# A change to a kernel

A Trainium2 kernel in raw Bass. Each change is traced through the code before it is run; then its result is given, and at the end why.

## The inputs

The reference program's inputs, by name, type and shape:

~~~text
L0_attn_x: float32 [2, 2048, 128]
L0_attn_Wq: float32 [8, 128, 128]
L0_attn_bq: float32 [8, 128]
L0_attn_Wk: float32 [8, 128, 128]
L0_attn_bk: float32 [8, 128]
L0_attn_Wv: float32 [8, 128, 128]
L0_attn_bv: float32 [8, 128]
L0_attn_Wo: float32 [8, 128, 128]
L0_attn_bo: float32 [8, 128]
L0_attn_ln1_s: float32 [8, 128]
L0_attn_ln1_b: float32 [8, 128]
L0_attn_Wf1: float32 [8, 128, 512]
L0_attn_bf1: float32 [8, 512]
L0_attn_Wf2: float32 [8, 512, 128]
L0_attn_bf2: float32 [8, 128]
L0_attn_ln2_s: float32 [8, 128]
L0_attn_ln2_b: float32 [8, 128]
L0_ffn_Wr: float32 [128, 8]
L0_ffn_W1: float32 [8, 128, 512]
L0_ffn_b1: float32 [8, 512]
L0_ffn_W2: float32 [8, 512, 128]
L0_ffn_b2: float32 [8, 128]
~~~

## The kernel

This version passes the check below. Parts that the changes do not touch are left out, as marked.

~~~python
import concourse.bass as bass
from concourse import mybir
from contextlib import ExitStack
L, D, F, E = 8, 128, 512, 8
T, P = 4096, 128
SEQ_TILES = 4
TS = 512
TILES = T // TS
STEPS = L * TILES
TT = T // P
MT = TT + E - 1
MTP = MT + 1
FC = F // P
EPS_LN, EPS_IN, EPS_Z = 1e-6, 1e-5, 1e-6
CQ, CK, CV, CF1 = 0, D, 2 * D, 3 * D
SCOLS = 3 * D + F
CO, CF2, CP = 0, D, D + F
BQ, BK, BV, BO, S1C, B1C, BF2, S2C, B2C, BF1 = range(10)
WCOLS = CP + 9 + FC
PAIRS = MTP // 2
MCOLS = 2 * F + FC
def build(nc, x, spack, wpack, wr, mpack, b2, out):
    f32, f32r, bf16, i32, u32 = mybir.dt.float32, mybir.dt.float32r, mybir.dt.bfloat16, mybir.dt.int32, mybir.dt.uint32
    ALU, ACT, AX = mybir.AluOpType, mybir.ActivationFunctionType, mybir.AxisListType
    ctx = ExitStack()
    with ctx:
        def sb(name, shape, dt=f32):
            return ctx.enter_context(nc.sbuf_tensor(name, shape, dt))
        def sem(name):
            return ctx.enter_context(nc.semaphore(name))
        xs = nc.dram_tensor("moe_in", (MTP * P, D), f32, kind="Internal").ap()
        ys = nc.dram_tensor("moe_out", (MTP * P, D), f32, kind="Internal").ap()
        x0 = sb("x0", [P, TT, D])
        xT = sb("xT", [P, T])
        w = sb("w", [P, 2, WCOLS])
        wst = sb("wst", [P, SCOLS])
        wh = sb("wh", [P, 2, SCOLS], f32r)
        wl = sb("wl", [P, 2, SCOLS], f32r)
        xh = sb("xh", [P, TS], f32r)
        xl = sb("xl", [P, TS], f32r)
        x1h = sb("x1h", [P, TS], f32r)
        x1l = sb("x1l", [P, TS], f32r)
        ident = sb("ident", [P, P])
        nil = sb("nil", [P, SCOLS])
        qz = sb("qz", [P, TILES, TS])
        mq = sb("mq", [P, 4, TS])
        kvz = sb("kvz", [P, 8, TS])
        kz, vz = kvz[:, 0:4, :], kvz[:, 4:8, :]
        xg = kvz[:, :, :].rearrange("p (t a) (b d) -> p (t a b) d", a=1, d=D)
# ... lines 50 to 56 stand in the diff
        x1 = sb("x1", [P, 2, TS])
        st = sb("st", [P, 2, 4, 6])
        ag = sb("ag", [P, 2, 4, 2])
        ve = sb("ve", [P, 2, 4])
        rstd = sb("rstd", [P, 2, 4])
        mhalf = sb("mhalf", [P, TT])
        kp = sb("kp", [P, TILES])
        kvp = sb("kvp", [P, TILES])
        ks = sb("ks", [P, 2, 6])
        nwo = sb("nwo", [P, 2, D])
# ... lines 67 to 72 left out
        wrs = sb("wrs", [P, E])
        rmx = sb("rmx", [P, TT])
        rd = sb("rd", [P, TT, E])
        re = sb("re", [P, TT, E])
        cand = sb("cand", [P, TT, E])
        cmx = sb("cmx", [P, TT])
        oh = sb("oh", [P, TT, E])
        ohb = sb("ohb", [P, TT, E], bf16)
        w8 = sb("w8", [P, E])
        psm = sb("psm", [P, TT])
        pmax = sb("pmax", [P, TT])
        tri = sb("tri", [P, P], bf16)
        onesb = sb("onesb", [P, P], bf16)
        tot = sb("tot", [P, TT, E])
        cum = sb("cum", [P, TT, E])
        onest = sb("onest", [P, TT])
        ntf = sb("ntf", [P, 4, E])
        nti = sb("nti", [P, 2, E], i32)
        slf = sb("slf", [P, TT])
        slot = sb("slot", [P, TT], u32)
        tix = sb("tix", [1, MTP])
        exf = sb("exf", [1, MTP])
        exi = sb("exi", [1, MTP], i32)
        ones_r = sb("ones_r", [1, P])
        wm = sb("wm", [P, 2, MCOLS])
        b2r = sb("b2r", [1, 2, D])
        mx = sb("mx", [P, 2, D])
        mxT = sb("mxT", [P, 2, D])
        mh = sb("mh", [P, 2, FC, P])
        my = sb("my", [P, 2, D])
        res = qz[:, 0:4, :].rearrange("p g (a d) -> p g a d", d=D)
        zero = nil[:, 0:TS]
        B = [ctx.enter_context(nc.psum_tensor(f"bank{i}", [P, TS], f32)) for i in range(8)]
        QKV, OB, O2, TOK, HB = B[0:2], B[2], B[3], B[4:6], B[6:8]
        in_x, in_w, in_r = [sem(f"in_x{i}") for i in range(4)], [sem(f"in_w{i}") for i in range(2)], sem("in_r")
        in_s, wh_d, wl_d, xh_d, xl_d, x1h_d, x1l_d = (sem(n) for n in ("in_s", "wh_d", "wl_d", "xh_d", "xl_d", "x1h_d", "x1l_d"))
        consts = sem("consts")
# ... lines 110 to 119 stand in the diff
        o_mm, o_gelu, h_mm, h_gelu, f2_mm, f2_gelu = (sem(n) for n in ("o_mm", "o_gelu", "h_mm", "h_gelu", "f2_mm", "f2_gelu"))
        y_d, tok_d, bn_d, ag_d, ve_d, rs_d, nrm_d, feat_d, xo_d = ([sem(f"{n}{i}") for i in (1, 2)] for n in
            ("y_d", "tok_d", "bn_d", "ag_d", "ve_d", "rs_d", "nrm_d", "feat_d", "xo_d"))
# ... lines 123 to 133 stand in the diff
            for j in range(LOOP.stop, STEPS + 2):
                step(j, lambda k: 0)
# ... lines 136 to 147 stand in the diff
        def lay(i):
            return i // TILES % 2
        def vec(i, c):
            return w[:, lay(i), CP + c:CP + c + 1]
        def seq(i):
            return i // SEQ_TILES % 2
        def nseq(i, n):
            return n(0.25) + i // SEQ_TILES + 1
        def wait_input(eng, a, n):
            if a >= TILES:
                eng.wait_ge(xo_d[1], n(1) + a - TILES + 1)
            else:
                eng.wait_ge(xT_d, a + 1)
            if a >= 1:
                eng.wait_ge(qkv_mm, n(3) + 3 * a)
        @block.sync
        def _(eng):
# ... lines 165 to 167 left out
            eng.dma_start(wrs[:, :], wr).then_inc(in_r, 16)
            eng.dma_start(wst[:, :], spack[0, :, :]).then_inc(in_s, 16)
# ... lines 170 to 172 left out
            xz = xs.rearrange("(p a) d -> p (a d)", p=P)
            for c in range(MTP * D // TS):
                eng.dma_start(xz[:, c * TS:(c + 1) * TS], zero).then_inc(zeroed, 16)
            def split_weights(m):
                eng.wait_ge(wl_d, m)
                eng.dma_start(wst[:, :], spack[bass.ds(m, 1), :, :].rearrange("l p c -> p (l c)")).then_inc(in_s, 16)
            def load_experts(row):
                for i in range(2):
                    ex = eng.value_load(exi[0:1, bass.ds(row + i, 1)], min_val=0, max_val=E - 1)
                    eng.dma_start(wm[:, i, :], mpack[bass.ds(ex, 1), :, :].rearrange("e p c -> p (e c)")).then_inc(m_w[i], 16)
# ... lines 183 to 191 stand in the diff
                if (j + 7) % TILES == 0 and (j + 7) // TILES < L:
                    m = (j + 7) // TILES
                    if m >= 2:
                        eng.wait_ge(xo_d[1], n(1) + j - 1)
# ... lines 196 to 206 stand in the diff
                eng.wait_ge(fin_r2, 4 * (g + 1))
                eng.dma_start(ov[g], res[:, g % 4, :, :]).then_inc(fin_st[g % 4], 16)
            for g in range(4):
                eng.wait_ge(fin_st[g], 16 * TILES // 4)
        @block.gpsimd
        def _(eng):
            eng.memset(nil[:, :], 0.0).then_inc(consts, 1)
            eng.memset(ident[:, :], 0.0).then_inc(consts, 1)
            eng.memset(mhalf[:, :], -0.5).then_inc(consts, 1)
            eng.memset(epst[:, :], EPS_LN).then_inc(consts, 1)
            eng.memset(one[:, :], 1.0).then_inc(consts, 1)
            eng.memset(onesb[:, :], 1.0).then_inc(consts, 1)
            eng.memset(onest[:, :], 1.0).then_inc(consts, 1)
            eng.memset(ones_r[:, :], 1.0).then_inc(consts, 1)
            eng.iota(w8[:, :], [[-1, E]], base=E, channel_multiplier=0, allow_small_or_imprecise_dtypes=True).then_inc(consts, 1)
            eng.iota(tix[:, :], [[1, MTP]], base=0, channel_multiplier=0, allow_small_or_imprecise_dtypes=True).then_inc(consts, 1)
            eng.wait_ge(consts, 10)
            eng.affine_select(out=ident[:, :], in_=ident[:, :], compare_op=ALU.not_equal, fill=1.0,
# ... lines 225 to 249 stand in the diff
                    norm_root(j - 2, 1, n)
                if ok(j):
                    norm_root(j, 0, n)
                if ok(a):
                    eng.wait_ge(xh_d, n(1) + a + 1)
                    eng.tensor_tensor(out=xl[:, :], in0=xT[:, tile_of(a)], in1=xh[:, :].bitcast(f32), op=ALU.subtract).then_inc(xl_d, 1)
                if ok(j):
                    eng.wait_ge(x1h_d, n(1) + j + 1)
# ... lines 258 to 282 stand in the diff
                    last.then_inc(m_h, 1)
                nc.scalar.preload_act_table_set("gelu_apprx_tanh_and_others")
            def step(j, n):
# ... lines 286 to 291 stand in the diff
                        eng.activation(hb[:, f, :], HB[f % 2][:, :], ACT.Gelu_apprx_tanh, bias=vec(j - 1, BF1 + f)).then_inc(h_gelu, 1)
                if ok(j - 2) and j % 2 == 0:
                    eng.wait_ge(feat_d[1], n(1) + j - 1)
                    eng.activation(xT[:, tile_of(j - 2)], OB[:, :], ACT.Identity, scale=vec(j - 2, S2C), bias=vec(j - 2, B2C)).then_inc(xo_d[1], 1)
                if ok(j + 6) and j % 2 == 0:
                    wait_input(eng, j + 6, n)
                    eng.activation(xh[:, :], xT[:, tile_of(j + 6)], ACT.Copy).then_inc(xh_d, 1)
                if j % 2:
                    window(j, n)
                if pair(j) is not None:
                    expert_gelus(pair(j), n)
# ... lines 303 to 311 left out
                if ok(a):
                    if a >= 4:
                        eng.wait_ge(KV_d, n(1) + a - 3)
                        eng.wait_ge(Q_d, n(1) + a - 3)
                    for c, (dst, b) in enumerate(((kz[:, a % 4, :], BK), (qz[:, a % TILES, :], BQ), (vz[:, a % 4, :], BV))):
                        if j % 2 == 0 or c == 2:
                            eng.wait_ge(qkv_mm, n(3) + 3 * a + c + 1)
                            if c == 2:
                                eng.wait_ge(qkv_ev, n(3) + 3 * a + 2)
                            eng.activation(dst, QKV[(3 * a + c) % 2][:, :], ACT.Identity, bias=vec(a, b)).then_inc(qkv_ev, 1)
            def window(j, n):
                ap = [a for a in (j + 4, j + 5) if ok(a)]
# ... lines 324 to 337 stand in the diff
                for g in sp:
                    eng.wait_ge(ln_d, n(1) + g + 1)
                    eng.activation(sz[:, g % 4, :], sz[:, g % 4, :], ACT.Exp, scale=-1.0).then_inc(s_d, 1)
                if ap or sp:
                    nc.scalar.preload_act_table_set("gelu_apprx_tanh_and_others")
            steps(eng, step)
        @block.vector
        def _(eng):
# ... lines 346 to 348 left out
            for t in range(TT):
                eng.wait_ge(st0_d, TT)
                last = eng.bn_aggr(ag0[:, t, :], st0[:, t, :])
            last.then_inc(ag0_d, 1)
            eng.wait_ge(rs0_d, 1)
            for t in range(TT):
                eng.tensor_scalar(xn[:, t, :], x0[:, t, :], ag0[:, t, 0:1], rs0[:, 1, t:t + 1],
                                  ALU.subtract, ALU.mult).then_inc(xn_d, 1)
            chain = [0]
            def link(ins):
                chain[0] += 1
# ... lines 360 to 401 stand in the diff
                    eng.tensor_tensor(out=ybuf[:, 0, :], in0=OB[:, :], in1=xT[:, tile_of(g)], op=ALU.add).then_inc(y_d[0], 1)
                else:
                    eng.wait_ge(f2_gelu, n(1) + g + 1)
                    eng.tensor_tensor(out=ybuf[:, 1, :], in0=O2[:, :], in1=x1[:, g % 2, :], op=ALU.add).then_inc(y_d[1], 1)
            def statistics(g, i, n):
                eng.wait_ge(tok_d[i], n(1) + g + 1)
                for c in range(4):
                    last = eng.bn_stats(st[:, i, c, :], TOK[i][:, c * P:(c + 1) * P])
                last.then_inc(bn_d[i], 1)
            def moments(g, i, n):
                eng.wait_ge(in_x[0], 16)
                eng.wait_ge(bn_d[i], n(1) + g + 1)
                for c in range(4):
                    last = eng.bn_aggr(ag[:, i, c, :], st[:, i, c, :])
                last.then_inc(ag_d[i], 1)
            def scale(g, i, n):
                eng.wait_ge(rs_d[i], n(1) + g + 1)
                for c in range(4):
# ... lines 420 to 427 stand in the diff
                eng.wait_ge(qkv_ev, n(3) + 3 * a + 3)
# ... lines 429 to 435 stand in the diff
                                         op0=ALU.add, op1=ALU.max).then_inc(Q_d, 1)
            def coefficients(a, n):
                s = seq(a)
                first = a % TILES - 3
                def nth(k):
                    return n(1.25) + 5 * (a // SEQ_TILES) + k
                eng.wait_ge(KV_d, n(1) + a + 1)
                eng.tensor_reduce(ks[:, s, 0:1], kp[:, first:first + 4], AX.X, ALU.add).then_inc(cchain, 1)
                eng.tensor_reduce(ks[:, s, 1:2], kvp[:, first:first + 4], AX.X, ALU.add).then_inc(cchain, 1)
                eng.wait_ge(cchain, nth(2))
                eng.tensor_scalar(ks[:, s, 2:3], ks[:, s, 0:1], 1.0 / EPS_Z, None, ALU.mult).then_inc(coef_d, 1)
                eng.tensor_scalar(ks[:, s, 3:4], ks[:, s, 0:1], 1e-30, None, ALU.max).then_inc(cchain, 1)
                eng.wait_ge(cchain, nth(3))
                eng.reciprocal(ks[:, s, 4:5], ks[:, s, 3:4]).then_inc(cchain, 1)
                eng.wait_ge(cchain, nth(4))
                eng.tensor_tensor(out=ks[:, s, 5:6], in0=ks[:, s, 1:2], in1=ks[:, s, 4:5], op=ALU.mult).then_inc(cchain, 1)
                eng.wait_ge(cchain, nth(5))
                eng.tensor_scalar(nwo[:, s, :], w[:, lay(a), CO:CO + D], ks[:, s, 5:6], -1.0, ALU.mult, ALU.mult).then_inc(nwo_d, 1)
            def step(j, n):
                a, p, g, b = j + 6, pair(j), j + 1, j + 4
                if ok(j - 2):
                    statistics(j - 2, 1, n)
                if ok(j):
                    add(j, 0, n)
                if ok(j - 2):
                    moments(j - 2, 1, n)
                if ok(j):
                    statistics(j, 0, n)
                    moments(j, 0, n)
# ... lines 465 to 471 stand in the diff
                        eng.wait_ge(feat_d[1], n(1) + j - 1)
                        eng.tensor_scalar(xT[:, tile_of(j - 2)], OB[:, :], vec(j - 2, S2C), vec(j - 2, B2C), ALU.mult, ALU.add).then_inc(xo_d[1], 1)
                    if ok(a):
                        wait_input(eng, a, n)
# ... lines 476 to 491 stand in the diff
                    eng.wait_ge(qkv_ev, n(3) + 3 * a)
# ... lines 493 to 507 stand in the diff
                    eng.tensor_scalar(bo2[:, seq(g):seq(g) + 1], QKV[(a + 1) % 2][:, 0:1], vec(g, BO), None, ALU.add).then_inc(bo_d, 1)
                if ok(j - 1):
                    add(j - 1, 1, n)
            steps(eng, step)
            for g in range(TILES):
                eng.wait_ge(fin_T, 4 * (g + 1))
                if g >= 4:
                    eng.wait_ge(fin_st[g % 4], 16)
                eng.tensor_tensor(out=res[:, g % 4, :, :], in0=B[g % 2][:, :].rearrange("p (a d) -> p a d", a=4),
                                  in1=x0[:, 4 * g:4 * g + 4, :], op=ALU.add).then_inc(fin_r1, 1)
                eng.wait_ge(fin_r1, g + 1)
                if g == 0:
                    eng.wait_ge(gathered, 16 * TT)
                for c in range(4):
                    t = 4 * g + c
                    eng.scalar_tensor_tensor(out=res[:, g % 4, c, :], in0=xg[:, t, :], scalar=pmax[:, t:t + 1],
                                             in1=res[:, g % 4, c, :], op0=ALU.mult, op1=ALU.add).then_inc(fin_r2, 1)
        @block.tensor
        def _(eng):
            eng.wait_ge(consts, 12)
            for g in range(TILES):
                eng.wait_ge(xn_d, 4 * (g + 1))
                if g >= 2:
# ... lines 531 to 545 stand in the diff
                eng.wait_ge(y_d[i], n(1) + g + 1)
                if g >= 1:
                    eng.wait_ge(nrm_d[i], n(1) + g)
                for c in range(4):
                    last = eng.transpose(TOK[i][:, c * P:(c + 1) * P], ybuf[:, i, c * P:(c + 1) * P], ident[:, :])
                last.then_inc(tok_d[i], 1)
            def to_features(g, i, n):
                eng.wait_ge(nrm_d[i], n(1) + g + 1)
                if i == 0 and g >= 2:
                    eng.wait_ge(xo_d[1], n(1) + g - 1)
                if i == 1 and g + 2 >= STEPS:
                    eng.wait_ge(xo_d[0], STEPS)
                    eng.wait_ge(xo_d[1], g)
                for c in range(4):
                    last = eng.transpose(OB[:, c * P:(c + 1) * P], nbuf[:, i, c * P:(c + 1) * P], ident[:, :])
                last.then_inc(feat_d[i], 1)
            def of_upper(out, i, c, high):
                eng.matmul(out, wh[:, lay(i), c:c + P], high, start=True, stop=False)
                eng.matmul(out, wl[:, lay(i), c:c + P], high, start=False, stop=False)
            def of_lower(out, i, c, low):
# ... lines 566 to 578 stand in the diff
                                          start=True, stop=True)
                    last.then_inc(m_f1, 1)
# ... lines 581 to 587 stand in the diff
                    last = eng.matmul(QKV[(a + 1) % 2][:, i * D:(i + 1) * D], ones_r[:, :], b2r[:, i, :], start=False, stop=True)
                last.then_inc(m_f2, 1)
            def project(a, n):
                def bank(c):
                    return QKV[(3 * a + c) % 2][:, :]
                if a % TILES == 0:
                    eng.wait_ge(in_w[lay(a)], n(1) + a // (2 * TILES) * 16 + 16)
                    eng.wait_ge(wl_d, n(0.125) + a // TILES + 1)
                eng.wait_ge(xh_d, n(1) + a + 1)
                for c in range(2):
                    if 3 * a + c >= 2:
                        eng.wait_ge(qkv_ev, n(3) + 3 * a + c - 1)
                    of_upper(bank(c), a, (CK, CQ)[c], xh[:, :])
                eng.wait_ge(xl_d, n(1) + a + 1)
                for c in range(2):
                    of_lower(bank(c), a, (CK, CQ)[c], xl[:, :]).then_inc(qkv_mm, 1)
                eng.wait_ge(qkv_ev, n(3) + 3 * a + 1)
                of_upper(bank(2), a, CV, xh[:, :])
                of_lower(bank(2), a, CV, xl[:, :]).then_inc(qkv_mm, 1)
# ... lines 607 to 615 left out
            def step(j, n):
                a, p, g = j + 6, pair(j), j - 1
                if ok(j):
                    eng.wait_ge(s_d, n(1) + j + 1)
                    if j % SEQ_TILES == 0:
# ... lines 621 to 624 left out
                    eng.matmul(OB[:, :], nwo[:, seq(j), :], sz[:, j % 4, :], start=True, stop=True).then_inc(o_mm, 1)
# ... lines 626 to 638 left out
                for f in range(FC):
# ... lines 640 to 644 left out
                                eng.wait_ge(h_gelu, n(4) + 4 * g + FC)
                            expert_up(p, n)
                    if ok(g):
                        eng.wait_ge(h_gelu, n(4) + 4 * g + f + 1)
                        last = eng.matmul(O2[:, :], W(g, CF2 + f * D), hb[:, f, :], start=(f == 0), stop=(f == FC - 1))
                        if f == FC - 1:
                            last.then_inc(f2_mm, 1)
                if ok(j):
# ... lines 653 to 659 stand in the diff
                if ok(j + 1) and (j + 1) % SEQ_TILES == 0:
# ... lines 661 to 666 stand in the diff
                if g >= 2:
                    eng.wait_ge(fin_r1, g - 1)
                for c in range(4):
                    eng.transpose(B[g % 2][:, c * P:(c + 1) * P], xT[:, g * TS + c * P:g * TS + (c + 1) * P], ident[:, :]).then_inc(fin_T, 1)
def kernel(**inputs):
    import numpy as np
    import concourse.bacc as bacc
    from concourse import mybir as mb
# ... lines 675 to 679 left out
    wf2 = at["Wf2"].reshape(L, FC, P, D).transpose(0, 2, 1, 3).reshape(L, P, FC * D)
    bf1 = at["bf1"].reshape(L, FC, P).transpose(0, 2, 1)
    spack = np.ascontiguousarray(np.concatenate([at["Wq"], at["Wk"], at["Wv"], at["Wf1"]], axis=2))
    wpack = np.ascontiguousarray(np.concatenate([at["Wo"], wf2, *vecs, bf1], axis=2))
    w2 = ff["W2"].reshape(E, FC, P, D).transpose(0, 2, 1, 3).reshape(E, P, FC * D)
    mpack = np.ascontiguousarray(np.concatenate([ff["W1"], w2, ff["b1"].reshape(E, FC, P).transpose(0, 2, 1)], axis=2))
    arrays = {"x": np.ascontiguousarray(at["x"]).reshape(T, D), "spack": spack, "wpack": wpack, "wr": np.ascontiguousarray(ff["Wr"]),
# ... lines 687 to 689 left out
    o = nc.dram_tensor("out", (T, D), mb.dt.float32, kind="ExternalOutput").ap()
    build(nc, *args, o)
    r = run(nc, [arrays], core_ids=[0])
    return r.results[0]["out"].reshape(2, T // 2, D)
~~~

## The check

Each version is built for the chip and then run in the instruction-level simulator with its race detector on. The run must end, and the outputs must be finite and agree with the reference within bounds. A version can fail by a data race, a semaphore race, a deadlock, NaN or inf, wrong values, a read of memory that it has not written, or a refusal by the build. The simulator fills memory that was never written with NaN and refuses most reads of bytes that still belong to an earlier tile.

## Change 1, to the kernel above

~~~diff
--- before.py
+++ after.py
@@ -50,7 +50,7 @@
         mk = sb("mk", [P, 4, TS])
         shx = sb("shx", [P, 8, TS])
         xn = shx[:, :, :].rearrange("p (t a) (b d) -> p (t a b) d", a=1, d=D)
-        sz = shx[:, 0:4, :]
+        sz = sb("sz", [P, 4, TS])
         hb = shx[:, 4:8, :]
         ybuf = sb("ybuf", [P, 2, TS])
         nbuf = sb("nbuf", [P, 2, TS])
@@ -110,10 +110,10 @@
         st0_d, ag0_d, ve0_d, rs0_d, xn_d = sem("st0_d"), sem("ag0_d"), sem("ve0_d"), sem("rs0_d"), sem("xn_d")
         xn_T, xT_d, logits_d, rchain, rexp = sem("xn_T"), sem("xT_d"), sem("logits_d"), sem("rchain"), sem("rexp")
         rdiff, onehot_d, counts_d, slots_d, expid_d = sem("rdiff"), sem("onehot_d"), sem("counts_d"), sem("slots_d"), sem("expid_d")
-        zeroed, scattered, gathered = sem("zeroed"), sem("scattered"), sem("gathered")
+        zeroed, scattered, gathered = sem("zeroed"), [sem(f"scattered{i}") for i in range(2)], sem("gathered")
         m_w = [sem(f"m_w{i}") for i in range(2)]
         m_T, m_xT, m_f1, m_h, m_f2, m_y, m_st = sem("m_T"), sem("m_xT"), sem("m_f1"), sem("m_h"), sem("m_f2"), sem("m_y"), sem("m_st")
-        qkv_mm, qkv_ev, min_d, exp_d = sem("qkv_mm"), sem("qkv_ev"), sem("min_d"), sem("exp_d")
+        qkv_mm, qkv_ev, min_d, exp_k, exp_q = (sem(n) for n in ("qkv_mm", "qkv_ev", "min_d", "exp_k", "exp_q"))
         K_d, KV_d, Q_d, cchain, coef_d, nwo_d, bo_mm, bo_d = (sem(n) for n in
             ("K_d", "KV_d", "Q_d", "cchain", "coef_d", "nwo_d", "bo_mm", "bo_d"))
         ln_d, s_d, eq_d = sem("ln_d"), sem("s_d"), sem("eq_d")
@@ -123,11 +123,13 @@
         fin_T, fin_r1, fin_r2, fin_st = sem("fin_T"), sem("fin_r1"), sem("fin_r2"), [sem(f"fin_st{i}") for i in range(4)]
         block = ctx.enter_context(nc.Block())
         LOOP = range(2, 50)
+        PSTEPS = (2, 4, 6, 8, 12, 14)
+        PTURN = len(PSTEPS)
         def steps(eng, step, first=-6):
             for j in range(first, LOOP.start):
                 step(j, lambda k: 0)
             with eng.Fori(0, len(LOOP) // 16, 1) as turn:
-                scaled = {k: eng.snap(turn * int(16 * k)) for k in (0.125, 0.25, 5 / 16, 1, 1.25, 2, 3, 4, 5, 15)}
+                scaled = {k: eng.snap(turn * int(16 * k)) for k in (0.125, 0.25, PTURN / 16, 1, 1.25, 2, 3, 4, 6, 18)}
                 n = scaled.get
                 for j in range(LOOP.start, LOOP.start + 16):
                     step(j, n)
@@ -136,12 +138,12 @@
         def ok(i):
             return 0 <= i < STEPS
         def pair(j):
-            if j == 0:
-                return 0
+            if j < LOOP.start:
+                return None
             if j < LOOP.stop:
                 k = (j - LOOP.start) % 16
-                return 1 + 5 * ((j - LOOP.start) // 16) + (0, 2, 6, 8, 12).index(k) if j > 0 and k in (0, 2, 6, 8, 12) else None
-            p = 1 + 5 * (len(LOOP) // 16) + (j - LOOP.stop) // 2
+                return PTURN * ((j - LOOP.start) // 16) + PSTEPS.index(k) if k in PSTEPS else None
+            p = PTURN * (len(LOOP) // 16) + (j - LOOP.stop) // 2
             return p if j % 2 == 0 and p < PAIRS else None
         def tile_of(i):
             return slice(i % TILES * TS, (i % TILES + 1) * TS)
@@ -183,9 +185,10 @@
                     eng.dma_start(b2r[0:1, i, :], b2[bass.ds(ex, 1), :]).then_inc(m_w[i], 16)
                     eng.dma_start(mx[:, i, :], xs[bass.ds((row + i) * P, P), :]).then_inc(m_w[i], 16)
             def step(j, n):
-                if j == -1:
+                if j == 2:
                     eng.wait_ge(expid_d, 1)
-                    eng.wait_ge(scattered, 16 * TT)
+                    for half in scattered:
+                        eng.wait_ge(half, 16 * TT // 2)
                     load_experts(0)
                 if j % TILES == TILES - 1 and 0 < (j + 9) // TILES < L:
                     split_weights(n(0.125) + (j + 9) // TILES)
@@ -196,11 +199,11 @@
                         eng.dma_start(w[:, m % 2, :], wpack[bass.ds(n(0.125) + m, 1), :, :].rearrange("l p c -> p (l c)")).then_inc(in_w[m % 2], 16)
                 p = pair(j)
                 if p is not None:
-                    eng.wait_ge(m_f2, n(5 / 16) + p + 1)
+                    eng.wait_ge(m_f2, n(PTURN / 16) + p + 1)
                     if p + 1 < PAIRS:
-                        load_experts(n(5 / 16) * 2 + 2 * (p + 1))
-                    eng.wait_ge(m_y, n(5 / 16) + p + 1)
-                    eng.dma_start(ys[bass.ds((n(5 / 16) + p) * (2 * P), 2 * P), :].rearrange("(i p) d -> p i d", i=2), my[:, :, :]).then_inc(m_st, 16)
+                        load_experts(n(PTURN / 16) * 2 + 2 * (p + 1))
+                    eng.wait_ge(m_y, n(PTURN / 16) + p + 1)
+                    eng.dma_start(ys[bass.ds((n(PTURN / 16) + p) * (2 * P), 2 * P), :].rearrange("(i p) d -> p i d", i=2), my[:, :, :]).then_inc(m_st, 16)
             steps(eng, step, first=-7)
             ov = out.rearrange("(g a p) d -> g p a d", p=P, a=4)
             for g in range(TILES):
@@ -225,25 +228,26 @@
                               base=0, pattern=[[-1, P]], channel_multiplier=1).then_inc(consts, 1)
             eng.affine_select(out=tri[:, :], in_=onesb[:, :], compare_op=ALU.is_gt, fill=0.0,
                               base=0, pattern=[[1, P]], channel_multiplier=-1).then_inc(consts, 1)
+            def split_weights(a, n):
+                eng.wait_ge(in_s, n(2) + 2 * a + 16)
+                eng.tensor_tensor(out=wh[:, lay(a), :], in0=wst[:, :], in1=nil[:, :], op=ALU.add).then_inc(wh_d, 1)
+                eng.wait_ge(wh_d, n(0.125) + a // TILES + 1)
+                eng.tensor_tensor(out=wl[:, lay(a), :], in0=wst[:, :], in1=wh[:, lay(a), :].bitcast(f32), op=ALU.subtract).then_inc(wl_d, 1)
             eng.wait_ge(ag0_d, 1)
             eng.tensor_scalar(rs0[:, 0, :], ag0[:, :, 1], EPS_IN, 1.0, ALU.add, ALU.mult).then_inc(ve0_d, 1)
             eng.wait_ge(ve0_d, 1)
             eng.tensor_tensor(out=rs0[:, 1, :], in0=rs0[:, 0, :], in1=mhalf[:, :], op=ALU.pow).then_inc(rs0_d, 1)
-            eng.wait_ge(slots_d, 1)
-            eng.wait_ge(zeroed, 16 * (MTP * D // TS))
-            for t in range(TT):
-                eng.indirect_dma_start(xs, bass.IndirectOffsetOnAxis(ap=slot[:, t:t + 1], axis=0),
-                                       xn[:, t, :], None).then_inc(scattered, 16)
+            split_weights(0, lambda k: 0)
+            SCATTER = {-4: (4, 5), -3: (6,), -2: (7,), -1: (0, 1), 0: (2,), 1: (3,)}
+            def scatter(first):
+                for t in range(first, first + 4):
+                    eng.indirect_dma_start(xs, bass.IndirectOffsetOnAxis(ap=slot[:, t:t + 1], axis=0),
+                                           xn[:, t, :], None).then_inc(scattered[t // (TT // 2)], 16)
             def norm_root(g, i, n):
                 eng.wait_ge(ag_d[i], n(1) + g + 1)
                 eng.tensor_tensor(out=ve[:, i, :], in0=ag[:, i, :, 1], in1=epst[:, :], op=ALU.add).then_inc(ve_d[i], 1)
                 eng.wait_ge(ve_d[i], n(1) + g + 1)
                 eng.tensor_tensor(out=rstd[:, i, :], in0=ve[:, i, :], in1=mhalf[:, 0:4], op=ALU.pow).then_inc(rs_d[i], 1)
-            def split_weights(a, n):
-                eng.wait_ge(in_s, n(2) + 2 * a + 16)
-                eng.tensor_tensor(out=wh[:, lay(a), :], in0=wst[:, :], in1=nil[:, :], op=ALU.add).then_inc(wh_d, 1)
-                eng.wait_ge(wh_d, n(0.125) + a // TILES + 1)
-                eng.tensor_tensor(out=wl[:, lay(a), :], in0=wst[:, :], in1=wh[:, lay(a), :].bitcast(f32), op=ALU.subtract).then_inc(wl_d, 1)
             def step(j, n):
                 a = j + 6
                 if ok(j - 2):
@@ -258,25 +262,32 @@
                     eng.tensor_tensor(out=x1l[:, :], in0=x1[:, j % 2, :], in1=x1h[:, :].bitcast(f32), op=ALU.subtract).then_inc(x1l_d, 1)
                 if ok(a + 1) and (a + 1) % TILES == 0:
                     split_weights(a + 1, n)
-                if j == 60:
-                    eng.wait_ge(m_st, 16 * PAIRS)
-                    eng.wait_ge(KV_d, STEPS)
-                    for t in range(TT):
+                if j == -4:
+                    eng.wait_ge(slots_d, 1)
+                    eng.wait_ge(zeroed, 16 * (MTP * D // TS))
+                if -4 <= j < 2:
+                    for q in SCATTER[j]:
+                        scatter(q * 4)
+                if 57 <= j < 61:
+                    if j == 57:
+                        eng.wait_ge(m_st, 16 * PAIRS)
+                    eng.wait_ge(KV_d, j + 4)
+                    for t in (*range(4 * (j - 57), 4 * (j - 56)), *range(4 * (j - 53), 4 * (j - 52))):
                         eng.indirect_dma_start(xg[:, t, :], None, ys,
                                                bass.IndirectOffsetOnAxis(ap=slot[:, t:t + 1], axis=0)).then_inc(gathered, 16)
-            split_weights(0, lambda k: 0)
             steps(eng, step)
         @block.scalar
         def _(eng):
             for g in range(TILES):
                 eng.wait_ge(xn_T, 4 * (g + 1))
                 eng.activation(xT[:, g * TS:(g + 1) * TS], B[g % 2][:, :], ACT.Copy).then_inc(xT_d, 1)
-            eng.wait_ge(rdiff, 1)
-            eng.activation(re[:, :, :].rearrange("p t e -> p (t e)"), rd[:, :, :].rearrange("p t e -> p (t e)"), ACT.Exp).then_inc(rexp, 1)
+            def probabilities():
+                eng.wait_ge(rdiff, 1)
+                eng.activation(re[:, :, :].rearrange("p t e -> p (t e)"), rd[:, :, :].rearrange("p t e -> p (t e)"), ACT.Exp).then_inc(rexp, 1)
             def expert_gelus(p, n):
                 nc.scalar.preload_act_table_set("gelu_and_others")
                 for i in range(2):
-                    eng.wait_ge(m_f1, n(5 / 16) * 2 + 2 * p + i + 1)
+                    eng.wait_ge(m_f1, n(PTURN / 16) * 2 + 2 * p + i + 1)
                     for f in range(FC):
                         last = eng.activation(mh[:, i, f, :], HB[i][:, f * P:(f + 1) * P], ACT.Gelu,
                                               bias=wm[:, i, 2 * F + f:2 * F + f + 1])
@@ -286,6 +297,8 @@
                 if ok(j):
                     eng.wait_ge(o_mm, n(1) + j + 1)
                     eng.activation(OB[:, :], OB[:, :], ACT.Gelu_apprx_tanh, bias=bo2[:, seq(j):seq(j) + 1]).then_inc(o_gelu, 1)
+                if j == 1:
+                    eng.wait_ge(scattered[1], 16 * TT // 2)
                 if ok(j - 1):
                     for f in range(FC):
                         eng.wait_ge(h_mm, n(4) + 4 * (j - 1) + f + 1)
@@ -324,14 +337,16 @@
                 sp = [g for g in (j + 1, j + 2) if ok(g)]
                 if ap or sp:
                     nc.scalar.preload_act_table_set("natural_log_exp_and_others")
+                if ap:
+                    eng.wait_ge(min_d, n(2) + 2 * ap[-1] + 2)
                 for a in ap:
-                    eng.wait_ge(min_d, n(2) + 2 * a + 2)
-                    eng.activation(mk[:, a % 4, :], mk[:, a % 4, :], ACT.Exp).then_inc(exp_d, 1)
-                    eng.activation(mq[:, a % 4, :], mq[:, a % 4, :], ACT.Exp).then_inc(exp_d, 1)
+                    eng.activation(mk[:, a % 4, :], mk[:, a % 4, :], ACT.Exp).then_inc(exp_k, 1)
+                for a in ap:
+                    eng.activation(mq[:, a % 4, :], mq[:, a % 4, :], ACT.Exp).then_inc(exp_q, 1)
+                if j == -3:
+                    probabilities()
                 for g in sp:
                     eng.wait_ge(Q_d, n(1) + g + 1)
-                    if j == -1 and g == 0:
-                        eng.wait_ge(scattered, 16 * TT)
                     if g % SEQ_TILES == 0:
                         eng.wait_ge(coef_d, nseq(g, n))
                     eng.activation(sz[:, g % 4, :], qz[:, g % TILES, :], ACT.Ln, scale=ks[:, seq(g), 2:3], bias=one[:, 0:1]).then_inc(ln_d, 1)
@@ -360,42 +375,45 @@
                 ins.then_inc(rchain, 1)
                 eng.wait_ge(rchain, chain[0])
             lg = B[2][:, 0:TT * E].rearrange("p (t e) -> p t e", e=E)
-            eng.wait_ge(logits_d, 1)
-            link(eng.tensor_reduce(rmx[:, :], lg, AX.X, ALU.max))
-            eng.tensor_tensor(out=rd[:, :, :], in0=lg, in1=rmx[:, :].unsqueeze(2).broadcast_to([P, TT, E]), op=ALU.subtract).then_inc(rdiff, 1)
-            eng.wait_ge(rdiff, 1)
-            link(eng.tensor_scalar(cand[:, :, :], rd[:, :, :], 0.0, None, ALU.is_ge))
-            link(eng.tensor_tensor(out=cand[:, :, :], in0=cand[:, :, :], in1=w8[:, :].unsqueeze(1).broadcast_to([P, TT, E]), op=ALU.mult))
-            link(eng.tensor_reduce(cmx[:, :], cand[:, :, :], AX.X, ALU.max))
-            link(eng.tensor_tensor(out=oh[:, :, :], in0=cand[:, :, :], in1=cmx[:, :].unsqueeze(2).broadcast_to([P, TT, E]), op=ALU.is_equal))
-            eng.tensor_copy(ohb[:, :, :], oh[:, :, :]).then_inc(onehot_d, 1)
-            eng.wait_ge(rexp, 1)
-            link(eng.tensor_reduce(psm[:, :], re[:, :, :], AX.X, ALU.add))
-            link(eng.reciprocal(pmax[:, :], psm[:, :]))
-            eng.wait_ge(counts_d, 1)
-            rank = B[4][:, 0:TT * E].rearrange("p (t e) -> p t e", e=E)
-            link(eng.tensor_copy(tot[:, :, :], B[3][:, 0:TT * E].rearrange("p (t e) -> p t e", e=E)))
-            for e in range(E):
-                last = eng.tensor_tensor_scan(cum[:, :, e], onest[:, :], tot[:, :, e], 0.0, ALU.mult, ALU.add)
-            link(last)
-            link(eng.tensor_scalar(ntf[:, 0, :], cum[:, TT - 1, :], float(P - 1), None, ALU.add))
-            link(eng.tensor_copy(nti[:, 0, :], ntf[:, 0, :]))
-            link(eng.tensor_scalar(nti[:, 1, :], nti[:, 0, :], 7, None, ALU.logical_shift_right))
-            link(eng.tensor_copy(ntf[:, 1, :], nti[:, 1, :]))
-            link(eng.tensor_tensor_scan(ntf[:, 2, :], onest[:, 0:E], ntf[:, 1, :], 0.0, ALU.mult, ALU.add))
-            link(eng.tensor_tensor(out=ntf[:, 3, :], in0=ntf[:, 2, :], in1=ntf[:, 1, :], op=ALU.subtract))
-            link(eng.tensor_tensor(out=cum[:, :, :], in0=cum[:, :, :], in1=tot[:, :, :], op=ALU.subtract))
-            link(eng.tensor_tensor(out=cum[:, :, :], in0=rank, in1=cum[:, :, :], op=ALU.add))
-            link(eng.scalar_tensor_tensor(out=cum[:, :, :], in0=ntf[:, 3, :].unsqueeze(1).broadcast_to([P, TT, E]), scalar=float(P),
-                                          in1=cum[:, :, :], op0=ALU.mult, op1=ALU.add))
-            link(eng.tensor_tensor(out=cum[:, :, :], in0=cum[:, :, :], in1=oh[:, :, :], op=ALU.mult))
-            link(eng.tensor_reduce(slf[:, :], cum[:, :, :], AX.X, ALU.add))
-            eng.tensor_copy(slot[:, :], slf[:, :]).then_inc(slots_d, 1)
-            link(eng.tensor_scalar(exf[:, :], tix[:, :], 0.0, -1.0, ALU.mult, ALU.add))
-            for e in range(E):
-                link(eng.scalar_tensor_tensor(out=exf[:, :], in0=tix[:, :], scalar=ntf[0:1, 3, e:e + 1],
-                                              in1=exf[:, :], op0=ALU.is_ge, op1=ALU.add))
-            eng.tensor_copy(exi[:, :], exf[:, :]).then_inc(expid_d, 1)
+            def choose():
+                eng.wait_ge(logits_d, 1)
+                link(eng.tensor_reduce(rmx[:, :], lg, AX.X, ALU.max))
+                eng.tensor_tensor(out=rd[:, :, :], in0=lg, in1=rmx[:, :].unsqueeze(2).broadcast_to([P, TT, E]), op=ALU.subtract).then_inc(rdiff, 1)
+                eng.wait_ge(rdiff, 1)
+                link(eng.tensor_scalar(cand[:, :, :], rd[:, :, :], 0.0, None, ALU.is_ge))
+                link(eng.tensor_tensor(out=cand[:, :, :], in0=cand[:, :, :], in1=w8[:, :].unsqueeze(1).broadcast_to([P, TT, E]), op=ALU.mult))
+                link(eng.tensor_reduce(cmx[:, :], cand[:, :, :], AX.X, ALU.max))
+                link(eng.tensor_tensor(out=oh[:, :, :], in0=cand[:, :, :], in1=cmx[:, :].unsqueeze(2).broadcast_to([P, TT, E]), op=ALU.is_equal))
+                eng.tensor_copy(ohb[:, :, :], oh[:, :, :]).then_inc(onehot_d, 1)
+            def place():
+                eng.wait_ge(counts_d, 1)
+                rank = B[4][:, 0:TT * E].rearrange("p (t e) -> p t e", e=E)
+                link(eng.tensor_copy(tot[:, :, :], B[3][:, 0:TT * E].rearrange("p (t e) -> p t e", e=E)))
+                for e in range(E):
+                    last = eng.tensor_tensor_scan(cum[:, :, e], onest[:, :], tot[:, :, e], 0.0, ALU.mult, ALU.add)
+                link(last)
+                link(eng.tensor_scalar(ntf[:, 0, :], cum[:, TT - 1, :], float(P - 1), None, ALU.add))
+                link(eng.tensor_copy(nti[:, 0, :], ntf[:, 0, :]))
+                link(eng.tensor_scalar(nti[:, 1, :], nti[:, 0, :], 7, None, ALU.logical_shift_right))
+                link(eng.tensor_copy(ntf[:, 1, :], nti[:, 1, :]))
+                link(eng.tensor_tensor_scan(ntf[:, 2, :], onest[:, 0:E], ntf[:, 1, :], 0.0, ALU.mult, ALU.add))
+                link(eng.tensor_tensor(out=ntf[:, 3, :], in0=ntf[:, 2, :], in1=ntf[:, 1, :], op=ALU.subtract))
+                link(eng.tensor_tensor(out=cum[:, :, :], in0=cum[:, :, :], in1=tot[:, :, :], op=ALU.subtract))
+                link(eng.tensor_tensor(out=cum[:, :, :], in0=rank, in1=cum[:, :, :], op=ALU.add))
+                link(eng.scalar_tensor_tensor(out=cum[:, :, :], in0=ntf[:, 3, :].unsqueeze(1).broadcast_to([P, TT, E]), scalar=float(P),
+                                              in1=cum[:, :, :], op0=ALU.mult, op1=ALU.add))
+                link(eng.tensor_tensor(out=cum[:, :, :], in0=cum[:, :, :], in1=oh[:, :, :], op=ALU.mult))
+                link(eng.tensor_reduce(slf[:, :], cum[:, :, :], AX.X, ALU.add))
+                eng.tensor_copy(slot[:, :], slf[:, :]).then_inc(slots_d, 1)
+                link(eng.tensor_scalar(exf[:, :], tix[:, :], 0.0, -1.0, ALU.mult, ALU.add))
+                for e in range(E):
+                    link(eng.scalar_tensor_tensor(out=exf[:, :], in0=tix[:, :], scalar=ntf[0:1, 3, e:e + 1],
+                                                  in1=exf[:, :], op0=ALU.is_ge, op1=ALU.add))
+                eng.tensor_copy(exi[:, :], exf[:, :]).then_inc(expid_d, 1)
+            def probability():
+                eng.wait_ge(rexp, 1)
+                link(eng.tensor_reduce(psm[:, :], re[:, :, :], AX.X, ALU.add))
+                link(eng.reciprocal(pmax[:, :], psm[:, :]))
             def add(g, i, n):
                 if i == 0:
                     eng.wait_ge(o_gelu, n(1) + g + 1)
@@ -420,8 +438,13 @@
                     last = eng.tensor_scalar(nbuf[:, i, c * P:(c + 1) * P], TOK[i][:, c * P:(c + 1) * P], ag[:, i, c, 0:1],
                                              rstd[:, i, c:c + 1], ALU.subtract, ALU.mult)
                 last.then_inc(nrm_d[i], 1)
+            def negatives(a, n):
+                eng.wait_ge(qkv_ev, n(3) + 3 * a + 1)
+                eng.tensor_scalar(mk[:, a % 4, :], kz[:, a % 4, :], 0.0, None, ALU.min).then_inc(min_d, 1)
+                eng.wait_ge(qkv_ev, n(3) + 3 * a + 2)
+                eng.tensor_scalar(mq[:, a % 4, :], qz[:, a % TILES, :], 0.0, None, ALU.min).then_inc(min_d, 1)
             def sums(a, n):
-                eng.wait_ge(exp_d, n(2) + 2 * a + 1)
+                eng.wait_ge(exp_k, n(1) + a + 1)
                 eng.scalar_tensor_tensor(out=mk[:, a % 4, :], in0=kz[:, a % 4, :], scalar=1.0, in1=mk[:, a % 4, :],
                                          op0=ALU.add, op1=ALU.max, accum_out=kp[:, a % TILES:a % TILES + 1]).then_inc(K_d, 1)
                 eng.wait_ge(K_d, n(1) + a + 1)
@@ -429,7 +452,7 @@
                 eng.scalar_tensor_tensor(out=vz[:, a % 4, :], in0=vz[:, a % 4, :], scalar=1.0, in1=mk[:, a % 4, :],
                                          op0=ALU.mult, op1=ALU.mult, accum_out=kvp[:, a % TILES:a % TILES + 1]).then_inc(KV_d, 1)
             def queries(a, n):
-                eng.wait_ge(exp_d, n(2) + 2 * a + 2)
+                eng.wait_ge(exp_q, n(1) + a + 1)
                 eng.tensor_scalar(mq[:, a % 4, :], mq[:, a % 4, :], -1.0, 1.0, ALU.add, ALU.add).then_inc(eq_d, 1)
                 eng.wait_ge(eq_d, n(1) + a + 1)
                 eng.scalar_tensor_tensor(out=qz[:, a % TILES, :], in0=qz[:, a % TILES, :], scalar=1.0, in1=mq[:, a % 4, :],
@@ -465,7 +488,7 @@
                 if ok(j - 2):
                     scale(j - 2, 1, n)
                 if p is not None:
-                    eng.wait_ge(m_T, n(5 / 16) + p + 1)
+                    eng.wait_ge(m_T, n(PTURN / 16) + p + 1)
                     eng.tensor_copy(mxT[:, :, :], QKV[a % 2][:, 0:2 * P].rearrange("p (i t) -> p i t", i=2)).then_inc(m_xT, 1)
                 if j % 2:
                     if ok(j - 2):
@@ -476,16 +499,14 @@
                         eng.tensor_copy(xh[:, :], xT[:, tile_of(a)]).then_inc(xh_d, 1)
                 if ok(j):
                     scale(j, 0, n)
-                if ok(b):
-                    sums(b, n)
-                    if b % SEQ_TILES == 3:
-                        coefficients(b, n)
-                    queries(b, n)
                 if ok(j) and j % 2:
                     eng.wait_ge(feat_d[0], n(1) + j + 1)
                     eng.tensor_scalar(x1[:, j % 2, :], OB[:, :], vec(j, S1C), vec(j, B1C), ALU.mult, ALU.add).then_inc(xo_d[0], 1)
                     eng.wait_ge(xo_d[0], n(1) + j + 1)
                     eng.tensor_copy(x1h[:, :], x1[:, j % 2, :]).then_inc(x1h_d, 1)
+                if ok(b) and b % SEQ_TILES == 3:
+                    sums(b, n)
+                    coefficients(b, n)
                 if ok(a) and j % 2:
                     if a >= 4:
                         eng.wait_ge(KV_d, n(1) + a - 3)
@@ -493,15 +514,25 @@
                     for c, (dst, v) in enumerate(((kz[:, a % 4, :], BK), (qz[:, a % TILES, :], BQ))):
                         eng.wait_ge(qkv_mm, n(3) + 3 * a + c + 1)
                         eng.tensor_scalar(dst, QKV[(3 * a + c) % 2][:, :], vec(a, v), None, ALU.add).then_inc(qkv_ev, 1)
-                if ok(a):
-                    eng.wait_ge(qkv_ev, n(3) + 3 * a + 1)
-                    eng.tensor_scalar(mk[:, a % 4, :], kz[:, a % 4, :], 0.0, None, ALU.min).then_inc(min_d, 1)
-                    eng.wait_ge(qkv_ev, n(3) + 3 * a + 2)
-                    eng.tensor_scalar(mq[:, a % 4, :], qz[:, a % TILES, :], 0.0, None, ALU.min).then_inc(min_d, 1)
+                if ok(b) and b % SEQ_TILES != 3:
+                    sums(b, n)
+                if j % 2 == 0:
+                    for i in (b - 1, b):
+                        if ok(i):
+                            queries(i, n)
+                    for i in (a - 1, a):
+                        if ok(i):
+                            negatives(i, n)
+                if j == -6:
+                    choose()
+                if j == -5:
+                    place()
+                if j == -3:
+                    probability()
                 if p is not None:
-                    eng.wait_ge(m_f2, n(5 / 16) + p + 1)
+                    eng.wait_ge(m_f2, n(PTURN / 16) + p + 1)
                     if p >= 1:
-                        eng.wait_ge(m_st, n(5) + 16 * p)
+                        eng.wait_ge(m_st, n(6) + 16 * p)
                     eng.tensor_copy(my[:, :, :], QKV[(a + 1) % 2][:, 0:2 * D].rearrange("p (i d) -> p i d", i=2)).then_inc(m_y, 1)
                 if ok(g) and g % SEQ_TILES == 0:
                     eng.wait_ge(bo_mm, nseq(g, n))
@@ -531,15 +562,17 @@
                     eng.wait_ge(xT_d, g - 1)
                 for c in range(4):
                     eng.transpose(B[g % 2][:, c * P:(c + 1) * P], xn[:, 4 * g + c, :], ident[:, :]).then_inc(xn_T, 1)
-            eng.wait_ge(in_r, 16)
-            for t in range(TT):
-                eng.wait_ge(xT_d, t // 4 + 1)
-                last = eng.matmul(B[2][:, t * E:(t + 1) * E], xT[:, t * P:(t + 1) * P], wrs[:, :], start=True, stop=True)
-            last.then_inc(logits_d, 1)
-            eng.wait_ge(onehot_d, 1)
-            ohv = ohb[:, :, :].rearrange("p t e -> p (t e)")
-            eng.matmul(B[3][:, 0:TT * E], onesb[:, :], ohv, start=True, stop=True)
-            eng.matmul(B[4][:, 0:TT * E], tri[:, :], ohv, start=True, stop=True).then_inc(counts_d, 1)
+            def logits():
+                eng.wait_ge(in_r, 16)
+                for t in range(TT):
+                    eng.wait_ge(xT_d, t // 4 + 1)
+                    last = eng.matmul(B[2][:, t * E:(t + 1) * E], xT[:, t * P:(t + 1) * P], wrs[:, :], start=True, stop=True)
+                last.then_inc(logits_d, 1)
+            def counts():
+                eng.wait_ge(onehot_d, 1)
+                ohv = ohb[:, :, :].rearrange("p t e -> p (t e)")
+                eng.matmul(B[3][:, 0:TT * E], onesb[:, :], ohv, start=True, stop=True)
+                eng.matmul(B[4][:, 0:TT * E], tri[:, :], ohv, start=True, stop=True).then_inc(counts_d, 1)
             def W(i, c, width=D):
                 return w[:, lay(i), c:c + width]
             def to_tokens(g, i, n):
@@ -566,13 +599,13 @@
                 return eng.matmul(out, wh[:, lay(i), c:c + P], low, start=False, stop=True)
             def expert_rows(p, a, n):
                 for i in range(2):
-                    eng.wait_ge(m_w[i], n(15) + 48 * p + 48)
+                    eng.wait_ge(m_w[i], n(18) + 48 * p + 48)
                 eng.wait_ge(qkv_ev, n(3) + 3 * a - 1)
                 for i in range(2):
                     last = eng.transpose(QKV[a % 2][:, i * P:(i + 1) * P], mx[:, i, :], ident[:, :])
                 last.then_inc(m_T, 1)
             def expert_up(p, n):
-                eng.wait_ge(m_xT, n(5 / 16) + p + 1)
+                eng.wait_ge(m_xT, n(PTURN / 16) + p + 1)
                 for i in range(2):
                     for f in range(FC):
                         last = eng.matmul(HB[i][:, f * P:(f + 1) * P], wm[:, i, f * P:(f + 1) * P], mxT[:, i, :],
@@ -581,7 +614,7 @@
             def expert_down(p, a, n):
                 eng.wait_ge(qkv_ev, n(3) + 3 * a + 2)
                 for i in range(2):
-                    eng.wait_ge(m_h, n(5 / 16) * 2 + 2 * p + i + 1)
+                    eng.wait_ge(m_h, n(PTURN / 16) * 2 + 2 * p + i + 1)
                     for f in range(FC):
                         eng.matmul(QKV[(a + 1) % 2][:, i * D:(i + 1) * D], mh[:, i, f, :], wm[:, i, F + f * D:F + (f + 1) * D],
                                    start=(f == 0), stop=False)
@@ -653,7 +686,7 @@
                     to_features(j, 0, n)
                 if ok(a):
                     if pair(j - 1) is not None:
-                        eng.wait_ge(m_y, n(5 / 16) + pair(j - 1) + 1)
+                        eng.wait_ge(m_y, n(PTURN / 16) + pair(j - 1) + 1)
                     project(a, n)
                 if p is not None:
                     expert_down(p, a, n)
@@ -661,6 +694,10 @@
                     eng.wait_ge(nwo_d, nseq(j + 1, n))
                     eng.wait_ge(qkv_ev, n(3) + min(3 * a + 2, 3 * STEPS))
                     eng.matmul(QKV[(a + 1) % 2][:, 0:1], W(j + 1, CO), ks[:, seq(j + 1), 5:6], start=True, stop=True).then_inc(bo_mm, 1)
+                if j == -6:
+                    logits()
+                if j == -5:
+                    counts()
             steps(eng, step)
             for g in range(TILES):
                 eng.wait_ge(xo_d[1], STEPS - TILES + g + 1)
~~~

### Trace

**Step 1. The diff, hunk by hunk.**
- SBUF: `sz` leaves `shx[:, 0:4]` for its own [P, 4, 512] fp32 buffer.
- Semaphores: `scattered` becomes two; `exp_d` splits into `exp_k` and `exp_q`.
- `steps`: `PSTEPS`/`PTURN` are added, giving six pairs per turn instead of five, with scales 6 and 18.
- `pair`: nothing before j = 2; pairs at k = 2, 4, 6, 8, 12, 14.
- Sync: the first `load_experts(0)` moves from `j == -1` to `j == 2`; pair counts use `PTURN`.
- GpSimd: `split_weights(0)` moves earlier; scatters go to j = -4..1, gathers to j = 57..60.
- Scalar: `probabilities()` moves to j = -3; a wait on `scattered[1]` is added at j = 1; the window issues its Exps grouped.
- Vector: routing becomes `choose`, `place` and `probability` at j = -6, -5, -3; `negatives` and `queries` are batched on even j.
- Tensor: `logits` and `counts` run at the ends of steps -6 and -5; m_w counts use `n(18)`.

**Step 2. Space.** The new `sz` costs 4·512·4 = 8192 bytes per partition. The large buffers include x0, xT, qz, kvz and shx at 16 KiB each; mq, mk, sz and wm at about 8 KiB; wh and wl at 7 KiB; xh/xl/x1h/x1l at 8 KiB together; and ybuf, nbuf, x1, mh at 4 KiB. With the rest, the printed part is near 175 KiB against roughly 208 KiB usable. The unprinted declarations are few, so nothing suggests an overflow.

**Step 3. `xn` under `hb`.** `xn` tiles t = 16..31 lie in `shx[:, 4:8]`, the bytes of `hb`. Does the first write of `hb` follow the scatter reads? `SCATTER` issues q = 4..7 at j = -4, -3, -2, which is t = 16..31, all 16 on `scattered[1]`, total 256. The scalar engine runs `eng.wait_ge(scattered[1], 16 * TT // 2)` at j = 1, before the first `hb` write (j - 1 = 0). Tiles 0..15 no longer share with `sz`. Closed by that wait.

**Step 4. The prologue chain.** Can the interleaved routing deadlock?
- Vector at -6: `negatives(0)` needs qkv_ev 1 and 2, evacuated by the scalar engine (even j). Then `choose` needs logits_d, given by PE at the end of step -6 after project(0). Project(0) needs wl_d 1, and `split_weights(0)` now precedes any wait on slots_d.
- PE at -5: `counts` needs onehot_d from `choose`. Vector at -5: `place` needs counts_d. Its K/Q evacuations for a = 1 come earlier in the same step, so project(1) can finish.
- GpSimd waits slots_d at j = -4, after its step -5 work.
- Vector at -3: `probability` needs rexp, from the scalar window at -3. That window needs min_d 6, and `negatives(1)`, `negatives(2)` were done at vector step -4.

No cycle appears. `lg` uses bank 2, and the counts use banks 3 and 4, before their step users at j ≥ 0.

**Step 5. Sums, queries and the window.** At odd j the scalar window produces exp_k for j+4 and j+5. Vector `sums(j+4)` at odd j needs count j+5, and at even j uses the previous window's second tile. At j = -1, `sums(3)` and `coefficients(3)` need exp_k 4, issued before the window waits on `coef_d`. The Ln at g = 0, 1 needs Q_d 2, and `queries` at j = -2 covers 1 and 2, so the count is reached. For reuse, the scalar engine's evacuation of a waits for Q_d at a-3, i.e. query a-4, issued on an earlier step. These counts agree.

**Step 6. Pair numbers.** k = (j - 2) % 16, so the body j = 2..17 has pairs at j = 4, 6, 8, 10, 14, 16, indexed 0..5. Three turns give 0..17; the tail gives j = 50 → 18 and j = 52 → 19, making PAIRS = 20. The m_w count per pair is 3 DMAs × 16 = 48, so a turn adds 288 = 18·16, matching `n(18)`. m_st per turn is 6·16 = 96 = 6·16, matching `n(6)`. All of this assumes one load per pair.

**Step 7. Is there one load per pair?** Sync has `if j == 2:` with `load_experts(0)`. `steps` unrolls `for j in range(first, LOOP.start)`, which ends at j = 1. Then `with eng.Fori(0, len(LOOP) // 16, 1) as turn:` contains `for j in range(LOOP.start, LOOP.start + 16): step(j, n)`, so j = 2 is the first step of the loop body. The Python test is decided while the body is traced; it does not see `turn`. The load therefore executes on every turn: 48/16 = 3 times, at real steps 2, 18 and 34. The old `j == -1` was outside the loop. The row passed is the constant 0, so each repeat fetches the experts and rows of pair 0.

**Step 8. What happens at real step 18?**
- Turn 0, j = 16: pair 5. Sync waits m_f2 ≥ 6, then `load_experts(0*2 + 12)` fills wm, b2r and mx for pair 6 and takes each m_w[i] from 288 to 336.
- Sync then waits m_y 6 and issues the store. At j = 17 it waits on xo_d[1] ≥ 16, an earlier step's result. At j = 15 the split-weight wait precedes this load. None of these waits mentions m_w.
- Turn 1, j = 2: expid_d ≥ 1 and both halves ≥ 256 have long been true. Sync issues DMAs into the same `wm[:, i, :]`, `b2r[0:1, i, :]`, `mx[:, i, :]`.

Does anything order the second writes after the first? The Trainium skill's DMA page says two DMAs on one queue are not ordered in completion; only the completion semaphore orders them. Sync does not wait for it, so this is an unordered write against write.

**Step 9. Readers too.** PE at real step 20 waits m_w ≥ 288 + 48 = 336, which pair 6's own load can meet. It then transposes `mx` and multiplies with `wm`, with no wait for the repeat load, whose total is 384. So DMA writes and PE reads are unordered as well. The same 336 can be made up from increments of both loads, a semaphore race on m_w. If everything landed early, pair 6 would use the rows and weights of pair 0, and ys would be wrong. No hang follows, since counts only run ahead.

**Step 10. Remaining places.** The gathers at 57..60 cover t = 0..31 in two groups of four, with KV_d waits j+4 = 61..64. Group 4(j-57) lands in the kz slice j-57 and group 4(j-53) in the vz slice j-57, the slot of a = j+3. KV_d of that tile is awaited. m_st 16·20 is awaited at 57, after the final pair at 52.

**Step 11. Weighing.** The repeated `load_experts(0)` is certain on every schedule from the second turn. The unordered DMA writes into wm, b2r and mx come first; the m_w ambiguity and wrong pair 6 values follow from the same line. The forecast is a failure by data race, with a semaphore race the nearest alternative.

Verdict before the run: it fails with a data race (chance of passing: 4 in 100).

### Result

The version failed with a data race.

~~~text
RaceCondition: Single-core race (core 0)
WRITE(wm) without proper synchronization with prior op WRITE(wm) that updates m_w0 to 304, but this WRITE only waited on m_w0 >= 288. Both are SDMA packets (numbered per (queue, engine) ring, over the whole run, in the order their producers registered them): prior is packets on HWDGE queue of SP (qSPDynamicHW) engines 0,1,2,3,4,5,6,7,8,9,10,11,12,13,14,15 (#63 on engine 0); current is packets on HWDGE queue of SP (qSPDynamicHW) engines 0,1,2,3,4,5,6,7,8,9,10,11,12,13,14,15 (#71 on engine 0): same ring (engine 0), but no packet from #63 up to (not including) #71 carries DMB or WB, and a bit on  [cut]
Prior Instruction I-550 :  SP DMACopy out=[dt.float32@wm_set:[[2056, 128], [1, 1028]], R64[SP_bcreg0_lo:SP_bcreg0_hi]] in=[dt.float32@mpack_set:R[SP_tmp_548][[1028, 128], [1, 1028]], R64[SP_bcreg0_lo:SP_bcreg0_hi]] queue=qSPDynamicHW mode=Copy oob_is_err=True cce_op=AluOpType.bypass single_packet=False ant_dge_precooked=True  update:S[m_w0]+=16
Current Instruction I-94 :  SP DMACopy out=[dt.float32@wm_set:[[2056, 128], [1, 1028]], R64[SP_bcreg0_lo:SP_bcreg0_hi]] in=[dt.float32@mpack_set:R[SP_tmp_92][[1028, 128], [1, 1028]], R64[SP_bcreg0_lo:SP_bcreg0_hi]] queue=qSPDynamicHW mode=Copy oob_is_err=True cce_op=AluOpType.bypass single_packet=False ant_dge_precooked=True  update:S[m_w0]+=16
~~~

## Trying a fix

Steps 7 and 8 found this fault. Prior I-550 is pair 6's `wm` load at real step 16, lifting `m_w0` from 288 to 304; current I-94 is the repeated `load_experts(0)`, ordered only after 288. The message is cut. The load must run once, before `Fori`.

~~~diff
--- before.py
+++ after.py
@@ -186,5 +186,5 @@
                     eng.dma_start(mx[:, i, :], xs[bass.ds((row + i) * P, P), :]).then_inc(m_w[i], 16)
             def step(j, n):
-                if j == 2:
+                if j == 1:
                     eng.wait_ge(expid_d, 1)
                     for half in scattered:
~~~

Step 1 is the last one unrolled before the loop, so `load_experts(0)` runs once and each pair adds 48 to each m_w semaphore. The new risk is a deadlock: sync now waits for the last scatter at step 1. The Pool's step 1 needs only layer 0 and the `wst` load requested at j = -1; layer 1's `w` is first needed by `project(8)` at step 2. A second fault hidden by the first remains possible. Chance of passing: 85 in 100.

The patched version passed the check.

The pass confirms the one-line patch and shows that the step 1 scatter wait causes no deadlock; the patched version was not run on a chip. The patch cures the fault: the repeated loads are gone. It gives up the placement of the first load at j = 2. Other hunks were not tested alone. The try's argument against a deadlock rests in part on left-out lines of sync and PE; the pass bears it out in the simulator only.

## Why change 1 failed

The rule that decides is the one step 8 takes from the Trainium skill's DMA page, sharpened here: within one ring, a later write is not ordered after an earlier write, so the second load needs a wait that proves the first complete, such as one for its full completion count, by sync itself or through another engine. Before the change, `j == -1` lay in the unrolled prologue and no load of these buffers came before it; each later load stands behind `m_f2`, which PE raises only after its own wait on `m_w`.

A chip would meet the fault too (not run): `m_w` also runs 48 ahead, so PE's wait of 384 for pair 7 no longer proves that pair 7's load has landed.

The trace in hindsight. The forecast was right: a data race. Steps 7 and 8 decided it, and their argument holds. One clause of step 8 is wrong: at j = 17 sync does not wait for an earlier step's result, since the Vector engine's step 17 itself, with tile j - 2 = 15, brings `xo_d[1]` to 16. That wait still does not cover pair 6's load, so the conclusion stands.

The result settles the write against write on `wm`. The second fault of step 9, the ambiguous wait of 336, is not shown by the message; the patched version lacks it, because one load per pair keeps the counts exact. Its pass also agrees with the closings of steps 3, 4, 5 and 10 in the simulator. Step 2 rested partly on declarations that are left out, and the passing build bears out that the buffers fit.

To carry over. When a one-time action guarded by a Python step number is moved, check whether that number falls in an unrolled part or in the body of a runtime loop. In the body it runs every turn; where it writes a buffer or raises a semaphore, check every order and count that assumes one run.
